# Macaron layer: mixture-of-experts FFN, multi-head latent attention, second mixture-of-experts FFN

A Trainium2 kernel in raw Bass, and a series of changes to it. Each change is traced through the code, then its result is given.

Each engine runs its own program, and all ordering between engines is by explicit semaphore counts. The attention part works through eight pairs of heads, ten score units a pair: the tensor engine writes scores, the vector engine masks them and takes row maxima in place, the scalar engine applies `Exp`, and the tensor engine transposes the probabilities and accumulates the contexts. Eight PSUM banks are shared by hand: `SCORE_BANK` gives each unit's bank, `HELD_BY` the earlier unit whose `Exp` must have freed it, and bank 7 serves both unit 9 and the query products of the next pairs. Queries are split into high and low parts in `stage` and moved by the sync engine into `uc`; contexts are divided by their sums on the Pool engine (the last head's on the vector engine), transposed by DMA and projected into the banks of `OUT_BANK`.

## The inputs

The reference program's inputs, by name, type and shape:

~~~text
L0_attn_x: float32 [2, 512, 256]
L0_attn_W_down: float32 [64, 256]
L0_attn_W_uk: float32 [2048, 64]
L0_attn_W_uv: float32 [2048, 64]
L0_attn_W_q: float32 [2048, 256]
L0_attn_W_o: float32 [256, 2048]
L0_ffn_gate_w: float32 [12, 256]
L0_ffn_w1: float32 [12, 32, 256]
L0_ffn_w2: float32 [12, 256, 32]
L0_ffn_w3: float32 [12, 32, 256]
~~~

## The kernel

This version passes the check below. Parts that the changes do not touch are left out, as marked.

~~~python
import concourse.bass as bass
from concourse import mybir
from contextlib import ExitStack
def bass_macaron_moe_mla_moe(
    nc: bass.Bass,
    x_in: bass.AP,
    W_down: bass.AP,
    W_uk: bass.AP,
    W_uv: bass.AP,
    W_q: bass.AP,
    W_o: bass.AP,
    gate_w: bass.AP,
    w1: bass.AP,
    w2: bass.AP,
    w3: bass.AP,
    out: bass.AP,
):
    F32 = mybir.dt.float32
    BF16 = mybir.dt.bfloat16
    FP16 = mybir.dt.float16
    I32 = mybir.dt.int32
    ALU = mybir.AluOpType
    ACT = mybir.ActivationFunctionType
    AX = mybir.AxisListType
    P = 128
    B, SEQ, D = x_in.shape
    T = B * SEQ
    NB = T // P
    SB = SEQ // P
    DC = D // P
    HALF = T // 2
    HB = HALF // P
    E, F, _ = w1.shape
    EF = E * F
    FC = EF // P
    EPC = P // F
    CAP = -(-T * 5 // (E * 4))
    LAT = W_down.shape[0]
    H = W_uk.shape[0] // P
    NP = H // 2
    SCALE = 1.0 / float(P) ** 0.5
    EPS = 1e-5
    HUGE = 1.5e38
    FAR = 3.4e38
    HEAD_UNITS = [[(0, 2, 0), (0, 0, 3 * P)], [(0, 3, 0)], [(0, 1, 0), (1, 1, 2 * P)],
                  [(1, 2, 0), (1, 0, 3 * P)], [(1, 3, 0)]]
    HU = len(HEAD_UNITS)
    UNITS = 2 * HU
    LAST_UNIT = [2, 4]
    SCORE_BANK = [0, 1, 2, 0, 1, 2, 0, 1, 2, 7]
    HELD_BY = [-4, -3, -2, 0, 1, 2, 3, 4, 5, None]
    QUERY_STEPS = [[7, 8, 9], [1, 2, 3]]
    Y_BANK = [0, 1, 2, 3, 4, 6, 0, 1]
    XT_BANK = [[6, 7], [4, 7]]
    M_BANK = [4, 5, 4, 5]
    N_BANK = [7, 6, 5, 3]
    LAT_BANK = [2, 1]
    FIRST_QUERY_BANK = [4, 0]
    OUT_BANK = [0, 1, 2, 7, 3, 0, 5, 4]
    x_d = x_in.rearrange("b s d -> (b s) d").rearrange("(n p) d -> p n d", p=P)
    out_d = out.rearrange("b s d -> (b s) d").rearrange("(n p) d -> p n d", p=P)
    ctx = ExitStack()
    with ctx:
        def sb(name, shape, dt):
            return ctx.enter_context(nc.sbuf_tensor(name, shape, dt))
        def sem(name):
            return ctx.enter_context(nc.semaphore(name))
# ... lines 68 to 75 left out
        X = sb("X", [P, NB, D], F32)
# ... lines 77 to 91 left out
        def within_cT(size, dt):
            at = taken[0]
            taken[0] += size * (2 if dt == F32 else 1)
            assert taken[0] <= NP * 2 * NB * P
            piece = cT_flat[:, at:taken[0]]
            return piece.bitcast(F32) if dt == F32 else piece
# ... lines 98 to 139 left out
        Mq = [sb("Mq_hi", [P, DC, H, LAT], BF16), sb("Mq_lo", [P, DC, H, LAT], BF16)]
        Nv = [sb("Nv_hi", [P, NP, D], BF16), sb("Nv_lo", [P, NP, D], BF16)]
        latT_hi = sb("latT_hi", [P, T], BF16)
        latT_lo = sb("latT_lo", [P, T], BF16)
        lat = sb("lat", [P, NB, 2 * LAT + 1], BF16)
        stage = sb("stage", [P, 2, T], BF16)
        u_raw = sb("u_raw", [P, HALF], F32)
        prob = sb("prob", [P, 2, SEQ], F32)
        pT_hi = sb("pT_hi", [P, 2, SEQ], FP16)
        pT_lo = sb("pT_lo", [P, 2, SEQ], FP16)
        nmax = sb("nmax", [P, UNITS, 2], F32)
        rsum = sb("rsum", [P, B, SB], F32)
        craw = sb("craw", [P, B, SB, LAT + 1], F32)
        cst = sb("cst", [P, B, SB, LAT], F32)
        bank = [ctx.enter_context(nc.psum_tensor(f"bank{i}", [P, 512], F32)) for i in range(8)]
# ... lines 155 to 201 left out
        n_lo = sem("n_lo")
        lat_ps = sem("lat_ps")
        lat_hi = sem("lat_hi")
        lat_lo = sem("lat_lo")
        lat_ready = sem("lat_ready")
        u_ps = sem("u_ps")
        u_taken = sem("u_taken")
        u_hi = sem("u_hi")
        u_lo = sem("u_lo")
        u_moved = [sem(f"u_moved{t}") for t in range(2)]
        s_ps = sem("s_ps")
        max_ready = sem("max_ready")
        prob_ready = sem("prob_ready")
# ... lines 215 to 240 left out
        N_W = 2 * DC + 3
        GATE_AT = D + DC * LAT
        def turned_lat(part):
            return bank[6][:, :].bitcast(BF16).rearrange("p (n r l) -> p n r l", n=NB, r=2)[:, :, part, :]
        def tokens(t):
            return slice(t * HALF, (t + 1) * HALF)
        def blk(n):
            return slice(n * P, (n + 1) * P)
        def beyond(i, j):
            return isinstance(i, int) and i * UNITS + j >= NP * UNITS
        @block.sync
        def _(sp):
            sp.dma_start(X[:, 0:HB // 2, :], x_d[:, 0:HB // 2, :]).then_inc(ld["x0"], 16)
            sp.dma_start(w3n[:, :, :], w3.rearrange("e f d -> (e f) d").rearrange("(j p) d -> p j d", p=P)).then_inc(ld["w3"], 16)
            sp.dma_start(gaten[:, :], gate_w).then_inc(ld["gate"], 16)
            for c in range(DC):
                sp.dma_start(w2n[:, c, :].rearrange("p (e f) -> p e f", e=E),
                             w2[:, blk(c), :].rearrange("e p f -> p e f")).then_inc(ld["w2"], 16)
            sp.dma_start(wdn[:, :], W_down).then_inc(ld["wd"], 16)
            for c in range(DC):
                sp.dma_start(wo[:, c, :], W_o[blk(c), :]).then_inc(ld[f"wo{c}"], 16)
            sp.dma_start(wq, W_q.rearrange("(h p) d -> p h d", p=P)).then_inc(ld["wq"], 16)
            sp.dma_start(wuk[:, :, :], W_uk.rearrange("(h p) l -> p h l", p=P)).then_inc(ld["wuk"], 16)
            sp.dma_start(wuv[:, :, :], W_uv.rearrange("(h p) l -> p h l", p=P)).then_inc(ld["wuv"], 16)
            for c in range(DC):
                for part, (parts_ready, ops) in enumerate(((wo_hi, 2), (wo_lo, 4))):
                    sp.wait_ge(parts_ready, ops * (c + 1))
                    sp.dma_start_transpose(woT[part][:, :, blk(c)], wo_hl[part][:, c, :]).then_inc(woT_ready, 16)
            def transpose_context(i, first, until, done):
                for part, c in enumerate((c_hi, c_lo)):
                    sp.dma_start_transpose(cT[:, i, part, first:until, :],
                                           c[:, i, first:until, :].rearrange("p n c -> p (n c)")).then_inc(done, 16)
            for i in range(NP):
                for t in range(2):
                    for part, ready in enumerate((u_hi, u_lo)):
                        sp.wait_ge(ready, i * 2 + (t + 1))
                        for side in range(2):
                            sp.dma_start(uc[LAT * part:LAT * (part + 1), i * 2 + side:i * 2 + side + 1, tokens(t)],
                                         stage[LAT * side:LAT * (side + 1), part:part + 1, tokens(t)]).then_inc(u_moved[t], 16)
                if i >= 2:
                    sp.wait_ge(clo_ready, B + 2 * B * (i - 1))
                    transpose_context(i - 2, 0, NB, cT_early)
            sp.wait_ge(clo_ready, B + 2 * B * (NP - 1))
            transpose_context(NP - 2, 0, NB, cT_mid)
            for b in range(B):
                sp.wait_ge(clo_ready, B + 2 * B * (NP - 1) + b + 1)
                sp.wait_ge(clo_last, b + 1)
                transpose_context(NP - 1, SB * b, SB * (b + 1), cT_last[b])
            for n in range(NB):
                sp.wait_ge(x_added[2], n + 1)
                sp.dma_start(out_d[:, n, :], X[:, n, :]).then_inc(stored, 16)
            sp.wait_ge(stored, 16 * NB)
        @block.gpsimd
        def _(pool):
# ... lines 295 to 301 left out
            nc.gpsimd.iota(rank_i[:, :, :], pattern=[[0, NB], [-1, E]], base=E, channel_multiplier=0).then_inc(const_step, 1)
            pool.wait_ge(const_step, 1)
            nc.gpsimd.affine_select(out=ident[:, :], in_=ident[:, :], compare_op=ALU.not_equal, fill=1.0,
                                    base=0, pattern=[[-1, P]], channel_multiplier=1)
# ... lines 306 to 319 left out
            def wo_low(c, part):
                pool.wait_ge(wo_hi, 2 * c + part // 2 + 1)
                cols = slice(part * (H * P // 4), (part + 1) * (H * P // 4))
                nc.gpsimd.tensor_tensor(wo_hl[1][:, c, cols], wo[:, c, cols], wo_hl[0][:, c, cols], ALU.subtract).then_inc(wo_lo, 1)
            def ffn(L):
# ... lines 325 to 344 left out
                for s in (0, 1, 3):
                    t, j = divmod(s, FC)
                    pool.wait_ge(hThi_ready[L], s + 1)
                    nc.gpsimd.tensor_tensor(hT_lo[:, j, tokens(t)], g[:, j, tokens(t)], hT_hi[:, j, tokens(t)],
                                            ALU.subtract).then_inc(hTlo_pool[L], 1)
            ffn(0)
            wo_low(1, 2)
            pool.wait_ge(hTlo_dve[0], 3)
            wo_low(1, 3)
            pool.wait_ge(wuv_hi, 1)
            for h in (0, H // 2):
                last = nc.gpsimd.tensor_tensor(wuv_hl[1][:, h:h + H // 2, :], wuv[:, h:h + H // 2, :],
                                               wuv_hl[0][:, h:h + H // 2, :], ALU.subtract)
            last.then_inc(wuv_lo, 1)
            pool.wait_ge(xn_ready[1], NB)
            for h in range(0, H // 2, 2):
                pool.wait_ge(wq_hi, h // (H // 4) + 1)
                nc.gpsimd.tensor_tensor(wq_hl[1][:, h:h + 2, :], wq[:, H // 2 + h:H // 2 + h + 2, :], wq_hl[0][:, h:h + 2, :], ALU.subtract)
            pool.wait_ge(wq_hi, 3)
            nc.gpsimd.tensor_tensor(wuk_hl[1], wuk[:, H // 2:H, :], wuk_hl[0], ALU.subtract).then_inc(wq_lo, 1)
            pool.wait_ge(n_hi, 4)
            def divide_context(i, side):
                for b in range(B):
                    of_head = slice(LAT * side, LAT * (side + 1))
                    pool.wait_ge(rsum_ready, i * (2 * B) + (side * B + b + 1))
                    pool.wait_ge(ctx_free, i * (2 * B) + (side * B + B + b + 1))
                    nc.gpsimd.tensor_tensor(cst[:, b, :, :], craw[:, b, :, 0:LAT],
                                            rsum[:, b, :].unsqueeze(2).to_broadcast([P, SB, LAT]), ALU.mult).then_inc(cst_ready, 1)
                    pool.wait_ge(cst_ready, i * (2 * B) + (side * B + b + 1))
                    hi, lo = (c[:, bass.ds(i, 1), SB * b:SB * (b + 1), of_head].rearrange("p i n l -> p (i n) l") for c in (c_hi, c_lo))
                    nc.gpsimd.tensor_copy(hi, cst[:, b, :, :]).then_inc(chi_ready, 1)
                    pool.wait_ge(chi_ready, i * (2 * B) + (side * B + b + 1))
                    nc.gpsimd.tensor_tensor(lo, cst[:, b, :, :], hi, ALU.subtract).then_inc(clo_ready, 1)
            def split_second_queries(i):
                pool.wait_ge(u_moved[1], i * 64)
                pool.wait_ge(u_taken, i)
                nc.gpsimd.tensor_copy(stage[:, 0, tokens(1)], u_raw[:, :]).then_inc(u_hi, 1)
                pool.wait_ge(u_hi, i * 2 + 2)
                nc.gpsimd.tensor_tensor(stage[:, 1, tokens(1)], u_raw[:, :], stage[:, 0, tokens(1)], ALU.subtract).then_inc(u_lo, 1)
            for i in range(NP - 1):
                split_second_queries(i + 1)
                for side in range(2):
                    divide_context(i, side)
            divide_context(NP - 1, 0)
            ffn(1)
        @block.scalar
        def _(act):
# ... lines 392 to 394 left out
            def layernorm_std(i, t):
                act.wait_ge(var_ready[i], t + 1)
                half = slice(t * HB, (t + 1) * HB)
                nc.scalar.activation(std[:, half], ve[:, half], ACT.Sqrt).then_inc(std_ready[i], 1)
            def wo_high(c, half):
                act.wait_ge(ld[f"wo{c}"], 16)
                cols = slice(half * (H * P // 2), (half + 1) * (H * P // 2))
                nc.scalar.copy(wo_hl[0][:, c, cols], wo[:, c, cols]).then_inc(wo_hi, 1)
            def split_xT(L, t):
                for c in range(DC):
                    act.wait_ge(xT_ps[2 * L], DC * t + c + 1)
                    nc.scalar.copy(xT_hi[:, c, tokens(t)], bank[XT_BANK[t][c]][:, :]).then_inc(xThi_ready[2 * L], 1)
                if t == 0:
                    for c in range(DC):
                        nc.scalar.copy(xT[:, c, :], bank[XT_BANK[0][c]][:, :]).then_inc(xT_32[L], 1)
            def ffn(L):
                def copy_h1(s):
                    act.wait_ge(h_ps[L], s + 1)
                    if s >= 2:
                        act.wait_ge(z_ready[L], s - 1)
                    nc.scalar.copy(h1c[:, s % 2, :], bank[2 * (s % 2)][:, :]).then_inc(h1_ready[L], 1)
                def silu(s):
                    t, j = divmod(s, FC)
                    act.wait_ge(z_ready[L], s + 1)
                    nc.scalar.activation(g[:, j, tokens(t)], g[:, j, tokens(t)], ACT.Silu).then_inc(silu_ready[L], 1)
                def split_h(s):
                    t, j = divmod(s, FC)
                    act.wait_ge(hw_ready[L], s + 1)
                    nc.scalar.copy(hT_hi[:, j, tokens(t)], g[:, j, tokens(t)]).then_inc(hThi_ready[L], 1)
# ... lines 424 to 454 left out
            for k, (src, dst) in enumerate(weight_splits()):
                act.wait_ge(w_ps, N_W if k >= N_W - 2 else k + 1)
                nc.scalar.copy(dst[0], src).then_inc(w_hi, 1)
                if k == 2 * DC - 1:
                    split_xT(0, 0)
                    layernorm_std(0, 1)
            ffn(0)
            act.wait_ge(ld["wuv"], 16)
            nc.scalar.copy(wuv_hl[0][:, :, :], wuv[:, :, :]).then_inc(wuv_hi, 1)
            layernorm_std(1, 0)
            def split_fold(k):
                act.wait_ge(m_ps, k + 1)
                hg, c = divmod(k, DC)
                nc.scalar.activation(Mq[0][:, c, 8 * hg:8 * hg + 8, :].rearrange("p h l -> p (h l)"), bank[M_BANK[k]][:, :],
                                     ACT.Copy, scale=SCALE).then_inc(m_hi, 1)
            def split_tokens(k):
                t, c = divmod(k, DC)
                act.wait_ge(xT_ps[1], k + 1)
                nc.scalar.copy(xT_hi[:, c, tokens(t)], bank[k][:, :]).then_inc(xThi_ready[1], 1)
            def split_W_q(half):
                heads = slice(H // 4 * half, H // 4 * (half + 1))
                nc.scalar.copy(wq_hl[0][:, heads, :], wq[:, H // 2:H, :][:, heads, :]).then_inc(wq_hi, 1)
            split_fold(0)
            layernorm_std(1, 1)
# ... lines 479 to 482 left out
            for k in range(DC):
                split_tokens(k)
            split_W_q(0)
            def split_N(k):
                act.wait_ge(n_ps, k + 1)
                nc.scalar.copy(Nv[0][:, 2 * k:2 * k + 2, :].rearrange("p h d -> p (h d)"), bank[N_BANK[k]][:, :]).then_inc(n_hi, 1)
            def take_queries(i):
                act.wait_ge(u_lo, i * 2)
                act.wait_ge(u_ps, i * 2 + 2)
                nc.scalar.copy(u_raw[:, :], bank[7][:, :]).then_inc(u_taken, 1)
            def split_queries(i, t):
                if not (isinstance(i, int) and i == 0):
                    act.wait_ge(u_moved[t], i * 64)
                act.wait_ge(u_ps, i * 2 + (t + 1))
                nc.scalar.copy(stage[:, 0, tokens(t)], bank[FIRST_QUERY_BANK[t] if isinstance(i, int) and i == 0 else 7][:, :]).then_inc(u_hi, 1)
            def exponent(i, j):
                u = j % UNITS
                act.wait_ge(max_ready, i * UNITS + (j + 1))
                for n, (b, q, at) in enumerate(HEAD_UNITS[u % HU]):
                    cols = slice(at, at + P * (q + 1))
                    last = nc.scalar.activation(prob[:, u % 2, cols], bank[SCORE_BANK[u]][:, cols], ACT.Exp,
                                                bias=nmax[:, u, n:n + 1], scale=-1.0)
                last.then_inc(prob_ready, 1)
            def split(i, j):
                act.wait_ge(pT_ps, i * UNITS + (j + 1))
                nc.scalar.copy(pT_hi[:, j % 2, :], bank[3 + j % 2][:, :]).then_inc(pThi_ready, 1)
            def take_second_context(i, side):
                src = bank[6][:, 0:SB * (LAT + 1)].rearrange("p (q l) -> p q l", q=SB)
                act.wait_ge(clo_ready, i * (2 * B) + (side * B + B))
                act.wait_ge(ctx_ps, i * (2 * B) + (side * B + B))
                nc.scalar.copy(craw[:, 1, :, :], src).then_inc(ctx_free, 1)
            def attention_step(i, j, queries=True, following=True):
                side, unit = divmod(j - 1, HU)
                if not beyond(i, j + 3):
                    exponent(i, j + 3)
                if j and unit == LAST_UNIT[1]:
                    take_second_context(i, side)
                if following and j == QUERY_STEPS[0][-1]:
                    split_queries(i + 2, 0)
                if queries and j == QUERY_STEPS[1][-1]:
                    take_queries(i + 1)
                if not beyond(i, j + 2):
                    split(i, j + 2)
            def split_latents(t):
                act.wait_ge(lat_ps, t + 1)
                nc.scalar.copy(latT_hi[:, tokens(t)], bank[LAT_BANK[t]][:, :]).then_inc(lat_hi, 1)
            split_N(0)
            for k in range(DC, 2 * DC):
# ... lines 531 to 533 left out
            act.wait_ge(ld["wuk"], 16)
            nc.scalar.copy(wuk_hl[0], wuk[:, H // 2:H, :]).then_inc(wq_hi, 1)
            split_N(2)
            split_queries(0, 0)
# ... lines 538 to 542 left out
            exponent(0, 0)
            exponent(0, 1)
            split_fold(3)
            split(0, 0)
            exponent(0, 2)
            split(0, 1)
            split_queries(1, 0)
            attention_step(0, 0)
            with act.Fori(0, NP - 2) as i:
                for j in range(1, UNITS + 1):
                    attention_step(i, j)
            for j in range(1, UNITS + 1):
                attention_step(NP - 2, j, following=False)
            for j in range(1, UNITS - 2):
                attention_step(NP - 1, j, queries=False, following=False)
            def split_last_context(b):
                act.wait_ge(ctx_free, (H - 1) * B + B + b + 1)
                nc.scalar.copy(c_hi[:, NP - 1, SB * b:SB * (b + 1), LAT:2 * LAT], cst[:, b, :, :]).then_inc(chi_last, 1)
            split_last_context(0)
            split_last_context(1)
            layernorm_std(2, 0)
# ... lines 564 to 567 left out
        def _(dve):
            steps = [0]
            def link(ins):
                steps[0] += 1
                ins.then_inc(dve_step, 1)
                dve.wait_ge(dve_step, steps[0])
            def variances(i, t):
                half = range(HB * t, HB * (t + 1))
                if i == 0:
                    dve.wait_ge(ld[f"x{t}"], 16 * (2 - t))
                for n in half:
                    nc.vector.bn_stats(st[:, n, :], X[:, n, :]).then_inc(st_ready, 1)
                aggregate(i, t)
            def statistics(k, n, waited):
                dve.wait_ge(x_added[k], waited)
                nc.vector.bn_stats(st[:, bass.ds(n, 1), :].rearrange("p a s -> p (a s)"),
                                   X[:, bass.ds(n, 1), :].rearrange("p a d -> p (a d)")).then_inc(st_ready, 1)
            def aggregate(i, t):
                half = range(HB * t, HB * (t + 1))
                dve.wait_ge(st_ready, NB * i + HB * (t + 1))
                for n in half:
                    last = nc.vector.bn_aggr(mv[:, n, :], st[:, n, :])
                link(last)
                nc.vector.tensor_scalar_add(ve[:, HB * t:HB * (t + 1)], mv[:, HB * t:HB * (t + 1), 1], EPS).then_inc(var_ready[i], 1)
            def normalise_tokens(i, t):
                dve.wait_ge(std_ready[i], t + 1)
                link(nc.vector.reciprocal(rstd[:, HB * t:HB * (t + 1)], std[:, HB * t:HB * (t + 1)]))
                for n in range(HB * t, HB * (t + 1)):
                    nc.vector.tensor_scalar(xn[:, n, :], X[:, n, :], mv[:, n, 0:1], rstd[:, n:n + 1],
                                            ALU.subtract, ALU.mult).then_inc(xn_ready[i], 1)
            def split_xT(L):
                for c in range(DC):
                    dve.wait_ge(xThi_ready[2 * L], DC + c + 1)
                    nc.vector.tensor_tensor(xT_lo[:, c, tokens(1)], bank[XT_BANK[1][c]][:, :], xT_hi[:, c, tokens(1)],
                                            ALU.subtract).then_inc(xTlo_ready[2 * L], 1)
            def split_weights(ks):
                for k, (src, dst) in enumerate(weight_splits()):
                    if k in ks:
                        dve.wait_ge(w_hi, N_W if k >= N_W - 2 else k + 1)
                        nc.vector.tensor_tensor(dst[1], src, dst[0], ALU.subtract).then_inc(w_lo, 1)
            def over_experts(v):
                return v.unsqueeze(2).to_broadcast([P, NB, E])
# ... lines 610 to 618 left out
                def product(s):
                    t, j = divmod(s, FC)
                    dve.wait_ge(h1_ready[L], s + 1)
                    nc.vector.tensor_tensor(g[:, j, tokens(t)], h1c[:, s % 2, :], bank[2 * (s % 2) + 1][:, :],
                                            ALU.mult).then_inc(z_ready[L], 1)
                def weigh(s):
                    t, j = divmod(s, FC)
                    dve.wait_ge(wexp_ps[L], s + 1)
                    dve.wait_ge(silu_ready[L], s + 1)
                    nc.vector.tensor_tensor(g[:, j, tokens(t)], g[:, j, tokens(t)], bank[5 + 2 * (s % 2)][:, :],
                                            ALU.mult).then_inc(hw_ready[L], 1)
                def split_h(s):
                    t, j = divmod(s, FC)
                    dve.wait_ge(hThi_ready[L], s + 1)
                    nc.vector.tensor_tensor(hT_lo[:, j, tokens(t)], g[:, j, tokens(t)], hT_hi[:, j, tokens(t)],
                                            ALU.subtract).then_inc(hTlo_dve[L], 1)
# ... lines 635 to 698 left out
            def split_fold(k):
                dve.wait_ge(m_hi, k + 1)
                hg, c = divmod(k, DC)
                hi, lo = (m[:, c, 8 * hg:8 * hg + 8, :].rearrange("p h l -> p (h l)") for m in Mq)
                nc.vector.scalar_tensor_tensor(out=lo, in0=bank[M_BANK[k]][:, :], scalar=SCALE, in1=hi,
                                               op0=ALU.mult, op1=ALU.subtract).then_inc(m_lo, 1)
            def split_tokens(k):
                t, c = divmod(k, DC)
                dve.wait_ge(xThi_ready[1], k + 1)
                nc.vector.tensor_tensor(xT_lo[:, c, tokens(t)], bank[k][:, :], xT_hi[:, c, tokens(t)],
                                        ALU.subtract).then_inc(xTlo_ready[1], 1)
# ... lines 710 to 713 left out
            def split_N(k):
                dve.wait_ge(n_hi, k + 1)
                hi, lo = (m[:, 2 * k:2 * k + 2, :].rearrange("p h d -> p (h d)") for m in Nv)
                nc.vector.tensor_tensor(lo, bank[N_BANK[k]][:, :], hi, ALU.subtract).then_inc(n_lo, 1)
            def split_queries(i, t):
                dve.wait_ge(u_hi, i * 2 + (t + 1))
                nc.vector.tensor_tensor(stage[:, 1, tokens(t)], bank[FIRST_QUERY_BANK[t] if isinstance(i, int) and i == 0 else 7][:, :], stage[:, 0, tokens(t)],
                                        ALU.subtract).then_inc(u_lo, 1)
            def row_max(i, j):
                u = j % UNITS
                dve.wait_ge(const_step, 2)
                dve.wait_ge(s_ps, i * UNITS + (j + 1))
                parts = HEAD_UNITS[u % HU]
                src = bank[SCORE_BANK[u]]
                for n, (b, q, at) in enumerate(parts):
                    last = nc.vector.tensor_tensor_reduce(
                        out=src[:, at:at + P * (q + 1)], in0=src[:, at:at + P * (q + 1)], in1=maskneg[:, SEQ - P * (q + 1):SEQ],
                        scale=-1.0, scalar=FAR, op0=ALU.add, op1=ALU.min, accum_out=nmax[:, u, n:n + 1])
                last.then_inc(max_ready, 1)
            def split(i, j):
                dve.wait_ge(pThi_ready, i * UNITS + (j + 1))
                nc.vector.tensor_tensor(pT_lo[:, j % 2, :], bank[3 + j % 2][:, :], pT_hi[:, j % 2, :],
                                        ALU.subtract).then_inc(pTlo_ready, 1)
            def take_context(i, side, b):
                src = bank[5 + b][:, 0:SB * (LAT + 1)].rearrange("p (q l) -> p q l", q=SB)
                dve.wait_ge(clo_ready, i * (2 * B) + (side * B + 1 + b))
                dve.wait_ge(ctx_ps, i * (2 * B) + (side * B + b + 1))
                nc.vector.tensor_copy(craw[:, b, :, :], src).then_inc(ctx_free, 1)
            def invert_sums(i, side):
                dve.wait_ge(ctx_free, i * (2 * B) + (side * B + 2 * B))
                nc.vector.reciprocal(rsum[:, :, :], craw[:, :, :, LAT]).then_inc(rsum_ready, B)
            def normalise_last(b):
                src = bank[5 + b][:, 0:SB * (LAT + 1)].rearrange("p (q l) -> p q l", q=SB)
                dve.wait_ge(clo_ready, (H - 1) * B + 1 + b)
                dve.wait_ge(ctx_ps, (H - 1) * B + b + 1)
                nc.vector.reciprocal(rsum[:, b, :], src[:, :, LAT]).then_inc(rsum_ready, 1)
                dve.wait_ge(rsum_ready, (H - 1) * B + b + 1)
                nc.vector.tensor_tensor(cst[:, b, :, :], src[:, :, 0:LAT],
                                        rsum[:, b, :].unsqueeze(2).to_broadcast([P, SB, LAT]), ALU.mult).then_inc(ctx_free, 1)
            def attention_step(i, j, queries=True, following=True):
                side, unit = divmod(j - 1, HU)
                if j and unit == LAST_UNIT[0]:
                    take_context(i, side, 0)
                if not beyond(i, j + 1):
                    split(i, j + 1)
                if not beyond(i, j + 4):
                    row_max(i, j + 4)
                if following and j == QUERY_STEPS[0][-1]:
                    split_queries(i + 2, 0)
                if j and unit == LAST_UNIT[-1]:
                    invert_sums(i, side)
            def split_latents(t):
                dve.wait_ge(lat_hi, t + 1)
                nc.vector.tensor_tensor(latT_lo[:, tokens(t)], bank[LAT_BANK[t]][:, :], latT_hi[:, tokens(t)],
                                        ALU.subtract).then_inc(lat_lo, 1)
            for k in range(2):
                split_N(k)
# ... lines 771 to 781 left out
                last = nc.vector.tensor_copy(lat[:, :, part * (LAT + 1):part * (LAT + 1) + LAT], turned_lat(part))
            last.then_inc(lat_ready, 1)
            split_fold(3)
            row_max(0, 2)
            split(0, 0)
            row_max(0, 3)
            split_queries(1, 0)
            attention_step(0, 0)
            for i in range(NP - 1):
                for j in range(1, UNITS + 1):
                    attention_step(i, j, following=i + 2 < NP)
            for j in range(1, UNITS - 2):
                attention_step(NP - 1, j, queries=False, following=False)
            def split_last_context(b):
                dve.wait_ge(chi_last, b + 1)
                hi, lo = (c[:, NP - 1, SB * b:SB * (b + 1), LAT:2 * LAT] for c in (c_hi, c_lo))
                nc.vector.tensor_tensor(lo, cst[:, b, :, :], hi, ALU.subtract).then_inc(clo_last, 1)
            def add_attention(n):
                dve.wait_ge(attn_ps, n + 1)
                nc.vector.tensor_tensor(X[:, n, :], X[:, n, :], bank[OUT_BANK[n]][:, 0:D], ALU.add).then_inc(x_added[1], 1)
            normalise_last(0)
            split(NP - 1, UNITS - 1)
# ... lines 804 to 818 left out
        def _(pe):
            mm = nc.tensor.matmul
            def split_product(dst, left, right, K, start=True, stop=True):
                terms = [(0, 0, k) for k in range(K)] + [(0, 1, k) for k in range(K)] + [(1, 0, k) for k in range(K)]
                for n, (a, b, k) in enumerate(terms):
                    last = mm(dst, left(k)[a], right(k)[b], start=start and n == 0, stop=stop and n == len(terms) - 1)
                return last
            def transpose_xn(i, t, banks):
                pe.wait_ge(xn_ready[i], HB * (t + 1))
                for c in range(DC):
                    for n in range(HB):
                        last = nc.tensor.transpose(bank[banks[c]][:, blk(n)], xn[:, HB * t + n, blk(c)], ident[:, :])
                    last.then_inc(xT_ps[i], 1)
# ... lines 832 to 846 left out
            def ffn(L):
                HIDDEN = [(0, n, w, k) for n in range(2) for w in range(2) for k in range(DC)]
                HI = len(HIDDEN)
# ... lines 850 to 870 left out
                def spread(s):
                    t, j = divmod(s, FC)
                    if s >= 2:
                        pe.wait_ge(hw_ready[L], s - 1)
                    mm(bank[5 + 2 * (s % 2)][:, :], sel[:, j, :], wgtT[:, tokens(t)], start=True, stop=True).then_inc(wexp_ps[L], 1)
# ... lines 876 to 890 left out
                def second_half():
                    if L == 0:
                        pe.wait_ge(w_lo, 2 * DC + 1)
                    else:
                        pe.wait_ge(x_added[1], NB)
                    pe.wait_ge(xT_32[L], DC)
                    transpose_xn(2 * L, 1, XT_BANK[1])
                FIRST, SECOND = (slice(k * NB * E, (k + 1) * NB * E) for k in range(2))
# ... lines 899 to 914 left out
                def positions():
                    rank_within(1, False, True).then_inc(pos_ps[L], 1)
                def transpose_weights():
                    pe.wait_ge(wgt_ready[L], 1)
                    for n in range(NB):
                        last = nc.tensor.transpose(bank[6][:, :].bitcast(BF16)[:, blk(n)], wgt_hl[:, n, :], identb[:, :])
                    last.then_inc(wgtT_ps[L], 1)
# ... lines 922 to 978 left out
            def fold_W_q(k):
                hg, c = divmod(k, DC)
                if hg == 0 and M_BANK[k] in Y_BANK:
                    pe.wait_ge(x_added[0], Y_BANK.index(M_BANK[k]) + 1)
                for h in range(8):
                    dst = bank[M_BANK[k]][:, LAT * h:LAT * (h + 1)]
                    if hg == 0:
                        last = mm(dst, wq[:, h, blk(c)], wuk[:, h, :], start=True, stop=True)
                    else:
                        last = split_product(dst, lambda _: [w[:, h, blk(c)] for w in wq_hl], lambda _: [w[:, h, :] for w in wuk_hl], 1)
                last.then_inc(m_ps, 1)
# ... lines 990 to 992 left out
            def fold_W_o(k):
                for h in range(4):
                    side = h % 2
                    last = split_product(bank[N_BANK[k]][LAT * side:LAT * (side + 1), D * (h // 2):D * (h // 2 + 1)],
                                         lambda _: [w[:, 4 * k + h, :] for w in wuv_hl],
                                         lambda _: [w[:, 4 * k + h, :] for w in woT], 1)
                last.then_inc(n_ps, 1)
            def queries(i, t):
                first = isinstance(i, int) and i == 0
                if not first:
                    pe.wait_ge(n_lo, 4)
                split_product(bank[FIRST_QUERY_BANK[t] if first else 7][:, :],
                              lambda k: [m[:, k, bass.ds(i * 2, 2), :].rearrange("p h l -> p (h l)") for m in Mq],
                              lambda k: [xT_hi[:, k, tokens(t)], xT_lo[:, k, tokens(t)]], DC).then_inc(u_ps, 1)
            def query_piece(i, t, piece):
                if t:
                    pe.wait_ge(u_lo, i * 2 + 1)
                elif piece == 0:
                    pe.wait_ge(prob_ready, (i - 1) * UNITS)
                m, x = ((0, 0), (0, 1), (1, 0))[piece]
                for k in range(DC):
                    last = mm(bank[7][:, :], Mq[m][:, k, bass.ds(i * 2, 2), :].rearrange("p h l -> p (h l)"),
                              (xT_hi, xT_lo)[x][:, k, tokens(t)], start=(piece == 0 and k == 0), stop=(piece == 2 and k == DC - 1))
                if piece == 2:
                    last.then_inc(u_ps, 1)
            def scores(i, j):
                u = j % UNITS
                first_use = {0: 0, 2: 1}
                if u in first_use:
                    pe.wait_ge(u_moved[first_use[u]], i * 64 + 64 * (j // UNITS + 1))
                if HELD_BY[u] is None:
                    if not (isinstance(i, int) and i == NP - 1):
                        pe.wait_ge(u_taken, i + 1)
                else:
                    held = HELD_BY[u] + j - u
                    if not (isinstance(i, int) and i * UNITS + held < 0):
                        pe.wait_ge(prob_ready, i * UNITS + (held + 1))
                dst = bank[SCORE_BANK[u]]
                for n, (b, q, at) in enumerate(HEAD_UNITS[u % HU]):
                    cols = slice(at, at + P * (q + 1))
                    keys = slice(SEQ * b, SEQ * b + P * (q + 1))
                    queries_of = uc[:, i * 2 + j // HU, SEQ * b + P * q:SEQ * b + P * (q + 1)]
                    mm(dst[:, cols], queries_of, latT_hi[:, keys], start=True, stop=False)
                    last = mm(dst[:, cols], queries_of, latT_lo[:, keys], start=False, stop=True)
                last.then_inc(s_ps, 1)
            def transposes(i, j):
                pe.wait_ge(prob_ready, i * UNITS + (j + 1))
                if not (isinstance(i, int) and i == 0 and j < 2):
                    pe.wait_ge(pTlo_ready, i * UNITS + (j - 1))
                for k in range(SB):
                    last = nc.tensor.transpose(bank[3 + j % 2][:, blk(k)], prob[:, j % 2, blk(k)], ident[:, :])
                last.then_inc(pT_ps, 1)
            def context(i, j):
                unit = j % HU
                if unit == 0 or unit == 2:
                    pe.wait_ge(ctx_free, i * (2 * B) + (j // HU * B + unit // 2 + 1))
                pe.wait_ge(pTlo_ready, i * UNITS + (j + 1))
                for b, q, at in HEAD_UNITS[unit]:
                    dst = bank[5 + b][:, q * (LAT + 1):(q + 1) * (LAT + 1)]
                    for k in range(q + 1):
                        n = SB * b + k
                        p_hi, p_lo = (p[:, j % 2, at + P * k:at + P * (k + 1)] for p in (pT_hi, pT_lo))
                        mm(dst, p_hi, lat[:, n, 0:LAT + 1], start=(k == 0), stop=False)
                        mm(dst[:, 0:LAT], p_hi, lat[:, n, LAT + 1:2 * LAT + 1], start=False, stop=False)
                        last = mm(dst, p_lo, lat[:, n, 0:LAT + 1], start=False, stop=(k == q))
                if unit in LAST_UNIT:
                    last.then_inc(ctx_ps, 1)
            def attention_step(i, j, with_queries=True, following=True):
                if not beyond(i, j + 4):
                    scores(i, j + 4)
                if following and j in QUERY_STEPS[0]:
                    query_piece(i + 2, 0, QUERY_STEPS[0].index(j))
                if with_queries and j in QUERY_STEPS[1]:
                    query_piece(i + 1, 1, QUERY_STEPS[1].index(j))
                context(i, j)
                if not beyond(i, j + 2):
                    transposes(i, j + 2)
            pe.wait_ge(wuv_lo, 1)
            pe.wait_ge(woT_ready, 16 * 2 * DC)
            def latents(t):
                split_product(bank[LAT_BANK[t]][:, :],
                              lambda k: [w[:, k, :, :].rearrange("p r l -> p (r l)") for w in wdT],
                              lambda k: [xT_hi[:, k, tokens(t)], xT_lo[:, k, tokens(t)]], DC).then_inc(lat_ps, 1)
            fold_W_o(0)
            transpose_xn(1, 0, [0, 1])
# ... lines 1078 to 1088 left out
            pe.wait_ge(wq_lo, 1)
            pe.wait_ge(u_lo, 1)
            fold_W_q(2)
            pe.wait_ge(n_lo, 2)
            pe.wait_ge(lat_lo, 2)
            for n in range(NB):
                for part, latT in enumerate((latT_hi, latT_lo)):
                    last = nc.tensor.transpose(turned_lat(part)[:, n, :], latT[0:LAT, blk(n)], identb[0:LAT, 0:LAT])
            last.then_inc(lat_ps, 1)
            pe.wait_ge(u_lo, 2)
            for j in range(2):
                scores(0, j)
            pe.wait_ge(n_lo, 3)
            fold_W_q(3)
            pe.wait_ge(n_lo, 4)
            transposes(0, 0)
            scores(0, 2)
            pe.wait_ge(m_lo, 3)
            transposes(0, 1)
            scores(0, 3)
            pe.wait_ge(lat_ready, 1)
            pe.wait_ge(m_lo, 4)
            queries(1, 0)
            attention_step(0, 0)
            with pe.Fori(0, NP - 2) as i:
                for j in range(1, UNITS + 1):
                    attention_step(i, j)
            for j in range(1, UNITS + 1):
                attention_step(NP - 2, j, following=False)
            TERMS = [(0, 0), (0, 1), (1, 0)]
            def project(n, first, until):
                for i in range(first, until):
                    for part, w in TERMS:
                        last = mm(bank[OUT_BANK[n]][:, 0:D], cT[:, i, part, n, :], Nv[w][:, i, :],
                                  start=(i == 0 and (part, w) == TERMS[0]), stop=(i == NP - 1 and (part, w) == TERMS[-1]))
                if until == NP:
                    last.then_inc(attn_ps, 1)
            ahead = {UNITS - 4: (0, 2), UNITS - 3: (2, 3), UNITS - 2: (3, 4), UNITS - 1: (4, NP - 2)}
            for j in range(1, UNITS):
                if j == min(ahead):
                    pe.wait_ge(cT_early, 16 * 2 * (NP - 2))
                if j in ahead:
                    project(0, *ahead[j])
                attention_step(NP - 1, j, with_queries=False, following=False)
            for n in range(1, HB):
                project(n, 0, NP - 2)
            pe.wait_ge(cT_mid, 16 * 2)
            pe.wait_ge(cT_last[0], 16 * 2)
            for n in range(HB):
                project(n, NP - 2, NP)
# ... lines 1139 to 1147 left out
_INS = ['L0_attn_x', 'L0_attn_W_down', 'L0_attn_W_uk', 'L0_attn_W_uv', 'L0_attn_W_q', 'L0_attn_W_o',
        'L0_ffn_gate_w', 'L0_ffn_w1', 'L0_ffn_w2', 'L0_ffn_w3']
_OUTS = [((2, 512, 256), 'float32')]
def kernel(**inputs):
# ... lines 1152 to 1157 left out
    for name in _INS:
        a = _np.ascontiguousarray(inputs[name])
        arrays[f"in_{name}_dram"] = a
        args.append(nc.dram_tensor(f"in_{name}_dram", a.shape, _mybir.dt.from_np(a.dtype), kind="ExternalInput").ap())
    for i, (shape, dtype) in enumerate(_OUTS):
        dt = _mybir.dt.from_np(_np.dtype(dtype))
        args.append(nc.dram_tensor(f"out_{i}_dram", shape, dt, kind="ExternalOutput").ap())
# ... lines 1165 to 1169 left out
~~~

## The check

Each version is built for the chip and then run in the instruction-level simulator with its race detector on. The run must end, and the outputs must be finite and agree with the reference within bounds. A version can fail by a data race (a PSUM bank conflict among them), a semaphore race, a deadlock, NaN or inf, wrong values, a read of memory that it has not written, or a refusal by the build. The simulator fills memory that was never written with NaN and refuses most reads of bytes that still belong to an earlier tile.

## Change 1, to the kernel above

~~~diff
--- before.py
+++ after.py
@@ -143,7 +143,6 @@
         latT_lo = sb("latT_lo", [P, T], BF16)
         lat = sb("lat", [P, NB, 2 * LAT + 1], BF16)
         stage = sb("stage", [P, 2, T], BF16)
-        u_raw = sb("u_raw", [P, HALF], F32)
         prob = sb("prob", [P, 2, SEQ], F32)
         pT_hi = sb("pT_hi", [P, 2, SEQ], FP16)
         pT_lo = sb("pT_lo", [P, 2, SEQ], FP16)
@@ -205,7 +204,6 @@
         lat_lo = sem("lat_lo")
         lat_ready = sem("lat_ready")
         u_ps = sem("u_ps")
-        u_taken = sem("u_taken")
         u_hi = sem("u_hi")
         u_lo = sem("u_lo")
         u_moved = [sem(f"u_moved{t}") for t in range(2)]
@@ -272,9 +270,9 @@
                                            c[:, i, first:until, :].rearrange("p n c -> p (n c)")).then_inc(done, 16)
             for i in range(NP):
                 for t in range(2):
-                    for part, ready in enumerate((u_hi, u_lo)):
-                        sp.wait_ge(ready, i * 2 + (t + 1))
-                        for side in range(2):
+                    sp.wait_ge(u_lo, i * 2 + (t + 1))
+                    for side in range(2):
+                        for part in range(2):
                             sp.dma_start(uc[LAT * part:LAT * (part + 1), i * 2 + side:i * 2 + side + 1, tokens(t)],
                                          stage[LAT * side:LAT * (side + 1), part:part + 1, tokens(t)]).then_inc(u_moved[t], 16)
                 if i >= 2:
@@ -375,14 +373,7 @@
                     nc.gpsimd.tensor_copy(hi, cst[:, b, :, :]).then_inc(chi_ready, 1)
                     pool.wait_ge(chi_ready, i * (2 * B) + (side * B + b + 1))
                     nc.gpsimd.tensor_tensor(lo, cst[:, b, :, :], hi, ALU.subtract).then_inc(clo_ready, 1)
-            def split_second_queries(i):
-                pool.wait_ge(u_moved[1], i * 64)
-                pool.wait_ge(u_taken, i)
-                nc.gpsimd.tensor_copy(stage[:, 0, tokens(1)], u_raw[:, :]).then_inc(u_hi, 1)
-                pool.wait_ge(u_hi, i * 2 + 2)
-                nc.gpsimd.tensor_tensor(stage[:, 1, tokens(1)], u_raw[:, :], stage[:, 0, tokens(1)], ALU.subtract).then_inc(u_lo, 1)
-            for i in range(NP - 1):
-                split_second_queries(i + 1)
+            with pool.Fori(0, NP - 1) as i:
                 for side in range(2):
                     divide_context(i, side)
             divide_context(NP - 1, 0)
@@ -486,10 +477,6 @@
             def split_N(k):
                 act.wait_ge(n_ps, k + 1)
                 nc.scalar.copy(Nv[0][:, 2 * k:2 * k + 2, :].rearrange("p h d -> p (h d)"), bank[N_BANK[k]][:, :]).then_inc(n_hi, 1)
-            def take_queries(i):
-                act.wait_ge(u_lo, i * 2)
-                act.wait_ge(u_ps, i * 2 + 2)
-                nc.scalar.copy(u_raw[:, :], bank[7][:, :]).then_inc(u_taken, 1)
             def split_queries(i, t):
                 if not (isinstance(i, int) and i == 0):
                     act.wait_ge(u_moved[t], i * 64)
@@ -506,21 +493,13 @@
             def split(i, j):
                 act.wait_ge(pT_ps, i * UNITS + (j + 1))
                 nc.scalar.copy(pT_hi[:, j % 2, :], bank[3 + j % 2][:, :]).then_inc(pThi_ready, 1)
-            def take_second_context(i, side):
-                src = bank[6][:, 0:SB * (LAT + 1)].rearrange("p (q l) -> p q l", q=SB)
-                act.wait_ge(clo_ready, i * (2 * B) + (side * B + B))
-                act.wait_ge(ctx_ps, i * (2 * B) + (side * B + B))
-                nc.scalar.copy(craw[:, 1, :, :], src).then_inc(ctx_free, 1)
             def attention_step(i, j, queries=True, following=True):
-                side, unit = divmod(j - 1, HU)
                 if not beyond(i, j + 3):
                     exponent(i, j + 3)
-                if j and unit == LAST_UNIT[1]:
-                    take_second_context(i, side)
                 if following and j == QUERY_STEPS[0][-1]:
                     split_queries(i + 2, 0)
                 if queries and j == QUERY_STEPS[1][-1]:
-                    take_queries(i + 1)
+                    split_queries(i + 1, 1)
                 if not beyond(i, j + 2):
                     split(i, j + 2)
             def split_latents(t):
@@ -752,14 +731,16 @@
                                         rsum[:, b, :].unsqueeze(2).to_broadcast([P, SB, LAT]), ALU.mult).then_inc(ctx_free, 1)
             def attention_step(i, j, queries=True, following=True):
                 side, unit = divmod(j - 1, HU)
-                if j and unit == LAST_UNIT[0]:
-                    take_context(i, side, 0)
+                if j and unit in LAST_UNIT:
+                    take_context(i, side, LAST_UNIT.index(unit))
                 if not beyond(i, j + 1):
                     split(i, j + 1)
                 if not beyond(i, j + 4):
                     row_max(i, j + 4)
                 if following and j == QUERY_STEPS[0][-1]:
                     split_queries(i + 2, 0)
+                if queries and j == QUERY_STEPS[1][-1]:
+                    split_queries(i + 1, 1)
                 if j and unit == LAST_UNIT[-1]:
                     invert_sums(i, side)
             def split_latents(t):
@@ -1022,7 +1003,7 @@
                     pe.wait_ge(u_moved[first_use[u]], i * 64 + 64 * (j // UNITS + 1))
                 if HELD_BY[u] is None:
                     if not (isinstance(i, int) and i == NP - 1):
-                        pe.wait_ge(u_taken, i + 1)
+                        pe.wait_ge(u_lo, i * 2 + 4)
                 else:
                     held = HELD_BY[u] + j - u
                     if not (isinstance(i, int) and i * UNITS + held < 0):
~~~

The change drops `u_raw` and `u_taken`, splits second-half queries on the scalar and vector engines, and has the vector engine take both contexts. Two things are to be checked: whether `u_lo` at `i * 2 + 4` means that bank 7 is free for unit 9's `scores`, and whether `take_context` and `invert_sums` overwrite `craw` and `rsum` only after `divide_context` has read them.

Bank 7 takes `query_piece(i + 1, 1, ...)` in steps 1 to 3 and `scores(i, 9)` in step 5. The scalar `split_queries(i + 1, 1)` copies the bank and raises `u_hi`; the vector one waits for `u_hi` at 2i + 4, reads the bank and raises `u_lo`. Pair 0 gives 2 increments, and the later vector calls run (1, 0), (1, 1), (2, 0), (2, 1) in program order, so count 2i + 4 is half 1 of pair i + 1. Both reads have ended by then. Pair 7 computes no further queries.

The sync engine's `B + 2 * B * (i - 1)` for pair `i - 2` shows that `clo_ready` counts from a base of 2. So `take_context(i, side, b)`, at 4i + 2·side + 1 + b, waits for the previous side's divide of the same `b`, whose `cst_ready` and `chi_ready` waits put the reads of `craw` and `rsum` before its `clo_ready`. Pool divides `b` = 0 before 1, and `take_context` for `b` = 1 precedes `invert_sums` in its step, so both rows of `rsum` have been read.

Verdict: it passes the check.

Result: the version passed the check.

## Change 2, to the kernel above

This one passes the check and is taken as given; a later change starts from it.

~~~diff
--- before.py
+++ after.py
@@ -1057,13 +1057,11 @@
                         last = mm(dst, p_lo, lat[:, n, 0:LAT + 1], start=False, stop=(k == q))
                 if unit in LAST_UNIT:
                     last.then_inc(ctx_ps, 1)
-            def attention_step(i, j, with_queries=True, following=True):
+            def attention_step(i, j, with_queries=True):
+                if with_queries and j in (1, 3):
+                    queries(i + 1, j // 2)
                 if not beyond(i, j + 4):
                     scores(i, j + 4)
-                if following and j in QUERY_STEPS[0]:
-                    query_piece(i + 2, 0, QUERY_STEPS[0].index(j))
-                if with_queries and j in QUERY_STEPS[1]:
-                    query_piece(i + 1, 1, QUERY_STEPS[1].index(j))
                 context(i, j)
                 if not beyond(i, j + 2):
                     transposes(i, j + 2)
@@ -1108,13 +1106,10 @@
             scores(0, 3)
             pe.wait_ge(lat_ready, 1)
             pe.wait_ge(m_lo, 4)
-            queries(1, 0)
             attention_step(0, 0)
-            with pe.Fori(0, NP - 2) as i:
+            with pe.Fori(0, NP - 1) as i:
                 for j in range(1, UNITS + 1):
                     attention_step(i, j)
-            for j in range(1, UNITS + 1):
-                attention_step(NP - 2, j, following=False)
             TERMS = [(0, 0), (0, 1), (1, 0)]
             def project(n, first, until):
                 for i in range(first, until):
@@ -1129,7 +1124,7 @@
                     pe.wait_ge(cT_early, 16 * 2 * (NP - 2))
                 if j in ahead:
                     project(0, *ahead[j])
-                attention_step(NP - 1, j, with_queries=False, following=False)
+                attention_step(NP - 1, j, with_queries=False)
             for n in range(1, HB):
                 project(n, 0, NP - 2)
             pe.wait_ge(cT_mid, 16 * 2)
~~~

## Change 3, on top of change 2

~~~diff
--- before.py
+++ after.py
@@ -47,16 +47,15 @@
     HU = len(HEAD_UNITS)
     UNITS = 2 * HU
     LAST_UNIT = [2, 4]
-    SCORE_BANK = [0, 1, 2, 0, 1, 2, 0, 1, 2, 7]
-    HELD_BY = [-4, -3, -2, 0, 1, 2, 3, 4, 5, None]
-    QUERY_STEPS = [[7, 8, 9], [1, 2, 3]]
+    SCORE_BANK = [0, 1, 7, 2, 0, 1, 2, 0, 1, 7]
+    HELD_BY = [-3, -2, -1, -4, 0, 1, 3, 4, 5, None]
     Y_BANK = [0, 1, 2, 3, 4, 6, 0, 1]
     XT_BANK = [[6, 7], [4, 7]]
     M_BANK = [4, 5, 4, 5]
     N_BANK = [7, 6, 5, 3]
     LAT_BANK = [2, 1]
     FIRST_QUERY_BANK = [4, 0]
-    OUT_BANK = [0, 1, 2, 7, 3, 0, 5, 4]
+    OUT_BANK = [2, 0, 1, 7, 3, 2, 5, 4]
     x_d = x_in.rearrange("b s d -> (b s) d").rearrange("(n p) d -> p n d", p=P)
     out_d = out.rearrange("b s d -> (b s) d").rearrange("(n p) d -> p n d", p=P)
     ctx = ExitStack()
@@ -491,7 +490,7 @@
                 act.wait_ge(u_ps, i * 2 + 2)
                 nc.scalar.copy(u_raw[:, :], bank[7][:, :]).then_inc(u_taken, 1)
             def split_queries(i, t):
-                if not (isinstance(i, int) and i == 0):
+                if not isinstance(i, int):
                     act.wait_ge(u_moved[t], i * 64)
                 act.wait_ge(u_ps, i * 2 + (t + 1))
                 nc.scalar.copy(stage[:, 0, tokens(t)], bank[FIRST_QUERY_BANK[t] if isinstance(i, int) and i == 0 else 7][:, :]).then_inc(u_hi, 1)
@@ -511,15 +510,15 @@
                 act.wait_ge(clo_ready, i * (2 * B) + (side * B + B))
                 act.wait_ge(ctx_ps, i * (2 * B) + (side * B + B))
                 nc.scalar.copy(craw[:, 1, :, :], src).then_inc(ctx_free, 1)
-            def attention_step(i, j, queries=True, following=True):
+            def attention_step(i, j, queries=True):
                 side, unit = divmod(j - 1, HU)
                 if not beyond(i, j + 3):
                     exponent(i, j + 3)
                 if j and unit == LAST_UNIT[1]:
                     take_second_context(i, side)
-                if following and j == QUERY_STEPS[0][-1]:
-                    split_queries(i + 2, 0)
-                if queries and j == QUERY_STEPS[1][-1]:
+                if queries and j == 1:
+                    split_queries(i + 1, 0)
+                if queries and j == 3:
                     take_queries(i + 1)
                 if not beyond(i, j + 2):
                     split(i, j + 2)
@@ -546,15 +545,12 @@
             split(0, 0)
             exponent(0, 2)
             split(0, 1)
-            split_queries(1, 0)
             attention_step(0, 0)
-            with act.Fori(0, NP - 2) as i:
+            with act.Fori(0, NP - 1) as i:
                 for j in range(1, UNITS + 1):
                     attention_step(i, j)
-            for j in range(1, UNITS + 1):
-                attention_step(NP - 2, j, following=False)
             for j in range(1, UNITS - 2):
-                attention_step(NP - 1, j, queries=False, following=False)
+                attention_step(NP - 1, j, queries=False)
             def split_last_context(b):
                 act.wait_ge(ctx_free, (H - 1) * B + B + b + 1)
                 nc.scalar.copy(c_hi[:, NP - 1, SB * b:SB * (b + 1), LAT:2 * LAT], cst[:, b, :, :]).then_inc(chi_last, 1)
@@ -750,7 +746,7 @@
                 dve.wait_ge(rsum_ready, (H - 1) * B + b + 1)
                 nc.vector.tensor_tensor(cst[:, b, :, :], src[:, :, 0:LAT],
                                         rsum[:, b, :].unsqueeze(2).to_broadcast([P, SB, LAT]), ALU.mult).then_inc(ctx_free, 1)
-            def attention_step(i, j, queries=True, following=True):
+            def attention_step(i, j, queries=True):
                 side, unit = divmod(j - 1, HU)
                 if j and unit == LAST_UNIT[0]:
                     take_context(i, side, 0)
@@ -758,8 +754,8 @@
                     split(i, j + 1)
                 if not beyond(i, j + 4):
                     row_max(i, j + 4)
-                if following and j == QUERY_STEPS[0][-1]:
-                    split_queries(i + 2, 0)
+                if queries and j == 1:
+                    split_queries(i + 1, 0)
                 if j and unit == LAST_UNIT[-1]:
                     invert_sums(i, side)
             def split_latents(t):
@@ -785,13 +781,12 @@
             row_max(0, 2)
             split(0, 0)
             row_max(0, 3)
-            split_queries(1, 0)
             attention_step(0, 0)
             for i in range(NP - 1):
                 for j in range(1, UNITS + 1):
-                    attention_step(i, j, following=i + 2 < NP)
+                    attention_step(i, j)
             for j in range(1, UNITS - 2):
-                attention_step(NP - 1, j, queries=False, following=False)
+                attention_step(NP - 1, j, queries=False)
             def split_last_context(b):
                 dve.wait_ge(chi_last, b + 1)
                 hi, lo = (c[:, NP - 1, SB * b:SB * (b + 1), LAT:2 * LAT] for c in (c_hi, c_lo))
@@ -1000,21 +995,10 @@
             def queries(i, t):
                 first = isinstance(i, int) and i == 0
                 if not first:
-                    pe.wait_ge(n_lo, 4)
+                    pe.wait_ge(u_lo, i * 2 + t)
                 split_product(bank[FIRST_QUERY_BANK[t] if first else 7][:, :],
                               lambda k: [m[:, k, bass.ds(i * 2, 2), :].rearrange("p h l -> p (h l)") for m in Mq],
                               lambda k: [xT_hi[:, k, tokens(t)], xT_lo[:, k, tokens(t)]], DC).then_inc(u_ps, 1)
-            def query_piece(i, t, piece):
-                if t:
-                    pe.wait_ge(u_lo, i * 2 + 1)
-                elif piece == 0:
-                    pe.wait_ge(prob_ready, (i - 1) * UNITS)
-                m, x = ((0, 0), (0, 1), (1, 0))[piece]
-                for k in range(DC):
-                    last = mm(bank[7][:, :], Mq[m][:, k, bass.ds(i * 2, 2), :].rearrange("p h l -> p (h l)"),
-                              (xT_hi, xT_lo)[x][:, k, tokens(t)], start=(piece == 0 and k == 0), stop=(piece == 2 and k == DC - 1))
-                if piece == 2:
-                    last.then_inc(u_ps, 1)
             def scores(i, j):
                 u = j % UNITS
                 first_use = {0: 0, 2: 1}
@@ -1022,7 +1006,7 @@
                     pe.wait_ge(u_moved[first_use[u]], i * 64 + 64 * (j // UNITS + 1))
                 if HELD_BY[u] is None:
                     if not (isinstance(i, int) and i == NP - 1):
-                        pe.wait_ge(u_taken, i + 1)
+                        pe.wait_ge(u_lo, i * 2 + 4)
                 else:
                     held = HELD_BY[u] + j - u
                     if not (isinstance(i, int) and i * UNITS + held < 0):
~~~

The change gives units 2 and 9 bank 7, reassigns `HELD_BY` and `OUT_BANK`, moves `split_queries(i + 1, 0)` to step 1, and replaces some waits by `u_lo`. Two things are to be checked: whether unit 2's `Exp` has read bank 7 before `queries` writes it, and whether `u_lo` at `i * 2 + 4` implies that `take_queries` has read bank 7 before unit 9's `scores`.

`SCORE_BANK[2]` is 7, so unit 2 of pair i occupies bank 7 until its `Exp` raises `prob_ready` to 10i + 3. `queries(i + 1, 0)` is the first call of step 1. The step before it ends in `transposes(i - 1, 12)`, or `transposes(0, 2)` for pair 0, which waits for 10i + 3. That `Exp` has therefore read the bank. `queries(i + 1, 1)` waits for `u_lo` 2i + 3, the vector subtract of half 0, which had waited for the scalar copy by `u_hi`.

`scores(i, 9)` waits for `u_lo` 2i + 4. The product for half 0 of pair i + 2 is issued later in the tensor program, so this count needs Pool's `split_second_queries(i + 1)`. That call waits for `u_taken` i + 1, raised by `take_queries(i + 1)` when its read of bank 7 completes. The following unit 2 waits, by `HELD_BY` of -1, for unit 9's `Exp`. In pair 7 bank 2 last holds unit 6, count 77, and `transposes(7, 7)` has waited for 78 before `project(0, 0, 2)`.

Verdict: it passes the check.

Result: the version passed the check.

## Change 4, on top of change 1

~~~diff
--- before.py
+++ after.py
@@ -737,10 +737,8 @@
                     split(i, j + 1)
                 if not beyond(i, j + 4):
                     row_max(i, j + 4)
-                if following and j == QUERY_STEPS[0][-1]:
-                    split_queries(i + 2, 0)
-                if queries and j == QUERY_STEPS[1][-1]:
-                    split_queries(i + 1, 1)
+                if queries and j in (1, 3):
+                    split_queries(i + 1, j // 2)
                 if j and unit == LAST_UNIT[-1]:
                     invert_sums(i, side)
             def split_latents(t):
~~~

The change makes the vector engine's `attention_step` call `split_queries(i + 1, j // 2)` at steps 1 and 3, in place of its calls at steps 9 and 3. Two things are to be checked: whether `u_lo` rises exactly once per half of each pair, the prologue's `split_queries(1, 0)` included, and whether each vector read of bank 7 finds the product of the half it splits.

The vector prologue still calls `split_queries(1, 0)`, which brings `u_lo` from pair 0's 2 to 3. Step 1 of pair 0 now calls `split_queries(0 + 1, 0)` again. Its wait, `u_hi` at 3, was met by the scalar copy that served the prologue call, so it holds nothing back, and this one half raises `u_lo` twice.

The tensor engine's `query_piece(1, 1, 0)`, also in step 1, waits for `u_lo` at `i * 2 + 1`, which is 3. The prologue call has supplied that, so the piece starts writing half 1's product into bank 7 straight after `scores(0, 5)`. The vector engine's newest wait on the tensor engine is `row_max(0, 5)`, for `s_ps` 6, raised by those same scores; the piece comes behind it. The repeated subtract therefore reads bank 7 for half 0 while half 1 is being accumulated there, with nothing ordering the two. The surplus `u_lo` would also reach 4 before half 1 is split and release unit 9's `scores` early, but those stand in step 5, so the collision in step 1 is met first.

Verdict: it fails with a data race.

Result: the version failed with a data race.

~~~text
PsumBankConflict: PSUM bank conflict (core 0): DVE READ(bank7) and the earlier PE WRITE(bank7) both use PSUM bank 7, partitions 0-31, and nothing orders them: the earlier instruction is PE instruction #485 and engine DVE is only synchronized with PE instructions through #483. Two engines may not access one 2048-byte PSUM bank within the same 32-partition quadrant at the same time, reads included and whether or not their bytes overlap (here partitions 0-127 on PE and 0-127 on DVE): the bank is one single-ported RAM per partition and the hardware does not arbitrate. On trn2 the NEFF runs to completion and NRT reports TRAINIUM_NC_ERROR_TYPE_PSUM_COLLISION (NRT_EXEC_COMPLETED_WITH_ERR, code 1004), a colliding read can return corrupted data and a colliding Activation or DVE write is mostly dropped; measured for every pairing of a PE write, an Activation read or write and a DVE read or write in one block, clean across quadrants and across banks. Order the two with a semaphore wait, or put them on different banks. (neuron-cc's scheduler fences such pairs, in a pass concourse does not run; Tile serializes the accesses to each PSUM bank.)
[cut]
~~~

## Change 5, to the kernel above

~~~diff
--- before.py
+++ after.py
@@ -758,8 +758,8 @@
                     split(i, j + 1)
                 if not beyond(i, j + 4):
                     row_max(i, j + 4)
-                if following and j == QUERY_STEPS[0][-1]:
-                    split_queries(i + 2, 0)
+                if queries and j in (1, 3):
+                    split_queries(i + 1, j // 2)
                 if j and unit == LAST_UNIT[-1]:
                     invert_sums(i, side)
             def split_latents(t):
@@ -785,7 +785,6 @@
             row_max(0, 2)
             split(0, 0)
             row_max(0, 3)
-            split_queries(1, 0)
             attention_step(0, 0)
             for i in range(NP - 1):
                 for j in range(1, UNITS + 1):
~~~

The change makes the vector engine call `split_queries(i + 1, j // 2)` at steps 1 and 3, and removes its step-9 and prologue calls. Two things are to be checked: whether `u_taken` covers every read of bank 7 before unit 9's `scores` overwrites it, and whether each half's low part in `stage` has one writer and one `u_lo` increment, with `split_second_queries` counted.

In pair 0 `take_queries(1)` copies bank 7 into `u_raw` and raises `u_taken` to 1. Only then does Pool's `split_second_queries(1)` copy the high part and bring `u_hi` to 4. The new vector call `split_queries(1, 1)` in step 3 waits for `u_hi` 4 and then reads bank 7. `scores(0, 9)` waits for `u_taken` 1 alone. Up to it the tensor engine needs `prob_ready` 7 and `pTlo_ready` 5; the latter comes from `split(0, 4)`, which the vector engine issues earlier in its step 3. So the scores of unit 9 can fill bank 7 while the vector engine still waits for Pool. `u_taken` covers the scalar read and not the vector one, and the two engines meet in bank 7 unordered.

Pool's subtract also writes `stage[:, 1, tokens(1)]` and raises `u_lo`, so that low part has two writers and two increments. Once those scores are in bank 7 this second fault comes later, because the vector subtract reads bank 7 before it writes `stage`. A chip is harmed too: the subtract can take scores for queries.

Verdict: it fails with a data race.

Result: the version failed with a data race.

~~~text
PsumBankConflict: PSUM bank conflict (core 0): DVE READ(bank7) and the earlier PE WRITE(bank7) both use PSUM bank 7, partitions 0-31, and nothing orders them: the earlier instruction is PE instruction #565 and engine DVE is only synchronized with PE instructions through #527. Two engines may not access one 2048-byte PSUM bank within the same 32-partition quadrant at the same time, reads included and whether or not their bytes overlap (here partitions 0-127 on PE and 0-127 on DVE): the bank is one single-ported RAM per partition and the hardware does not arbitrate. On trn2 the NEFF runs to completion and NRT reports TRAINIUM_NC_ERROR_TYPE_PSUM_COLLISION (NRT_EXEC_COMPLETED_WITH_ERR, code 1004), a colliding read can return corrupted data and a colliding Activation or DVE write is mostly dropped; measured for every pairing of a PE write, an Activation read or write and a DVE read or write in one block, clean across quadrants and across banks. Order the two with a semaphore wait, or put them on different banks. (neuron-cc's scheduler fences such pairs, in a pass concourse does not run; Tile serializes the accesses to each PSUM bank.)
[cut]
~~~

## Change 6, on top of change 3

~~~diff
--- before.py
+++ after.py
@@ -754,8 +754,8 @@
                     split(i, j + 1)
                 if not beyond(i, j + 4):
                     row_max(i, j + 4)
-                if queries and j == 1:
-                    split_queries(i + 1, 0)
+                if queries and j in (1, 3):
+                    split_queries(i + 1, j // 2)
                 if j and unit == LAST_UNIT[-1]:
                     invert_sums(i, side)
             def split_latents(t):
@@ -1006,7 +1006,7 @@
                     pe.wait_ge(u_moved[first_use[u]], i * 64 + 64 * (j // UNITS + 1))
                 if HELD_BY[u] is None:
                     if not (isinstance(i, int) and i == NP - 1):
-                        pe.wait_ge(u_lo, i * 2 + 4)
+                        pe.wait_ge(u_taken, i + 1)
                 else:
                     held = HELD_BY[u] + j - u
                     if not (isinstance(i, int) and i * UNITS + held < 0):
~~~

The change makes the vector engine call `split_queries` for both halves, at steps 1 and 3, and has unit 9's `scores` wait on `u_taken`. Two things are to be checked: whether the second half's low part in `stage` is written and counted in `u_lo` once, with `split_second_queries` included, and whether `u_taken` orders every read of bank 7 before those `scores`.

For pair 1's second half, Pool's `split_second_queries(1)` waits for `u_taken` 1, copies the high part and brings `u_hi` to 4. It then waits for `u_hi` 4, writes `stage[:, 1, tokens(1)]` and raises `u_lo`. The vector engine's new call in step 3, `split_queries(1, 1)`, waits for the same `u_hi` 4, writes the same slice of `stage` and raises `u_lo` as well. One count releases both subtracts, and neither waits for the other, so two engines write the same bytes unordered. Pair 1 then adds 3 to `u_lo` and leaves it at 5, the count `queries(2, 1)` asks for, so half 0 of pair 2 can be overwritten in bank 7 unread. That harms a chip too.

`u_taken` is raised by the scalar copy in `take_queries`, ahead of the vector read of bank 7, so it does not order that read before `scores(0, 9)`. This second fault comes later: after the product the tensor engine still has `scores(0, 7)`, `scores(0, 8)`, two contexts and two rounds of `transposes` before it. The double write of `stage` is met first.

Verdict: it fails with a data race.

Result: the version failed with a data race.

~~~text
RaceCondition: Single-core race (core 0)
WRITE(stage) without proper synchronization with prior op WRITE(stage) which is DVE instruction #162, but this WRITE is only synchronized with DVE instructions through #155.
Prior Instruction I-1174 : DVE TensorTensor wait:S[u_hi]>=4 out=[dt.bfloat16@stage_set+1536:[[2048, 128], [1, 512]]] in=[dt.float32@bank7_set:[[512, 128], [1, 512]], dt.bfloat16@stage_set+512:[[2048, 128], [1, 512]]] op=AluOpType.subtract  update:S[u_lo]++1
Current Instruction I-303 :  PL TensorTensor wait:S[u_hi]>=4 out=[dt.bfloat16@stage_set+1536:[[2048, 128], [1, 512]]] in=[dt.float32@u_raw_set:[[512, 128], [1, 512]], dt.bfloat16@stage_set+512:[[2048, 128], [1, 512]]] op=AluOpType.subtract  update:S[u_lo]++1
~~~
